# Unsplit fp32 products for the first piece of each block in the last deferred group of the adjacency product

A Trainium2 kernel in raw Bass, reviewed for correctness before it was run.

## The reference

~~~python
import numpy as np
import jax
import jax.numpy as jnp
def _softmax(x, axis=-1):
    return jax.nn.softmax(x, axis=axis)
def _gelu(x):
    return jax.nn.gelu(x, approximate=True)
def _silu(x):
    return jax.nn.silu(x)
def _sigmoid(x):
    return jax.nn.sigmoid(x)
def _layernorm(x, axis=-1, eps=1e-5):
    m = jnp.mean(x, axis=axis, keepdims=True)
    v = jnp.var(x, axis=axis, keepdims=True)
    return (x - m) / jnp.sqrt(v + eps)
def _scatter_add(tgt, idx, src, axis=0):
    return tgt.at[idx].add(src)
def _segment_sum(src, seg, n):
    return jax.ops.segment_sum(src, seg, n)
kernel_name = 'mk_adj_resnorm_d1_adj_128_269211'
def setup_inputs(seed: int = 0):
    np.random.seed(seed)
    _w = jnp.asarray
    def _rec_inputs():
        import jax
        import jax.numpy as jnp
        _gk = jax.random.key(seed)
        x = -9.806e-05 + 1 * jax.random.normal(jax.random.fold_in(_gk, 1), (8192, 128), jnp.float32)
        _a = jax.random.bernoulli(jax.random.fold_in(_gk, 2), 0.00390625, (8192, 8192))
        _a = jnp.logical_or(_a, jnp.eye(8192, dtype=bool))
        _af = _a.astype(jnp.float32)
        _af = _af * jax.random.uniform(jax.random.fold_in(_gk, 3), (8192, 8192), jnp.float32, 0.05, 1)
        adj = _af
        return x, adj
    x, adj = _rec_inputs()
    def _L0_gnn_setup():
        import jax, jax.numpy as jnp
        import numpy as np
        def _lap_mul(A, x):
            d = 1.0 / jnp.sqrt(jnp.sum(A, axis=-1))
            return d[:, None] * (A @ (d[:, None] * x))
        key = jax.random.key(seed)
        k1, k2, k3, k4, k5, k6 = jax.random.split(key, 6)
        N, D_IN, D_OUT = (4096, 128, 128)
        x = jax.random.normal(k1, (N, D_IN), dtype=jnp.float32)
        A = jax.random.uniform(k2, (N, N), dtype=jnp.float32)
        s1 = 1.0 / np.sqrt(D_IN)
        W1 = jax.random.uniform(k3, (D_IN, D_OUT), minval=-s1, maxval=s1, dtype=jnp.float32)
        b1 = jax.random.uniform(k4, (D_OUT,), minval=-s1, maxval=s1, dtype=jnp.float32)
        W2 = jax.random.uniform(k5, (D_IN, D_OUT), minval=-s1, maxval=s1, dtype=jnp.float32)
        b2 = jax.random.uniform(k6, (D_OUT,), minval=-s1, maxval=s1, dtype=jnp.float32)
        return {'x': x, 'A': A, 'W1': W1, 'b1': b1, 'W2': W2, 'b2': b2, 'sigma': 1, 'k': 4}
    _L0_gnn_all = _L0_gnn_setup()
    _L0_gnn_in = {k: v for k, v in _L0_gnn_all.items() if k in ('W1', 'b1', 'W2', 'b2', )}
    del _L0_gnn_all
    return {
        "x": x,
        "adj": adj,
        "L0_gnn_W1": _L0_gnn_in["W1"],
        "L0_gnn_b1": _L0_gnn_in["b1"],
        "L0_gnn_W2": _L0_gnn_in["W2"],
        "L0_gnn_b2": _L0_gnn_in["b2"],
    }
def reference(x, adj, L0_gnn_W1, L0_gnn_b1, L0_gnn_W2, L0_gnn_b2):
    import jax
    import jax.numpy as jnp
    def _L0_gnn_ref(x, A, W1, b1, W2, b2, sigma, k):
        import jax, jax.numpy as jnp
        import numpy as np
        def _lap_mul(A, x):
            d = 1.0 / jnp.sqrt(jnp.sum(A, axis=-1))
            return d[:, None] * (A @ (d[:, None] * x))
        z = _lap_mul(A, x) @ W1 + b1
        z = jax.nn.leaky_relu(z, negative_slope=0.1)
        sq = jnp.sum(z * z, axis=-1)
        d2 = sq[:, None] + sq[None, :] - 2.0 * (z @ z.T)
        d2 = jnp.maximum(d2, 0.0)
        S = jnp.sqrt(d2 + 1e-10)
        S = jnp.exp(-S / (2.0 * sigma))
        order = jnp.argsort(-S, axis=-1)
        ranks = jnp.argsort(order, axis=-1)
        S = jnp.where(ranks < k, S, 0.0)
        A2 = S + A
        out = _lap_mul(A2, x) @ W2 + b2
        return out
    x = _layernorm(x + _L0_gnn_ref(x, adj, L0_gnn_W1, L0_gnn_b1, L0_gnn_W2, L0_gnn_b2, 1, 4), axis=-1)
    return x
_drawn_inputs = setup_inputs
def setup_inputs(seed=0):
    import zlib
    import numpy as np
    out = dict(_drawn_inputs(seed))
    spreads = {}
    factors = {}
    for name, (base, spread) in spreads.items():
        noise = np.random.default_rng([zlib.crc32(name.encode()), seed]).standard_normal(out[name].shape)
        drawn = base * np.exp(spread * noise) if base else spread * noise
        out[name] = jnp.asarray(drawn.astype(out[name].dtype))
    for name, factor in factors.items():
        out[name] = (out[name] * factor).astype(out[name].dtype)
    return out
~~~

## The kernel before

This version passed the check below.

Parts that the change does not touch are left out, as marked.

~~~python
import itertools
import numpy as np
import concourse.bass as bass
from concourse import mybir
from contextlib import ExitStack
F32 = mybir.dt.float32
F32R = mybir.dt.float32r
U32 = mybir.dt.uint32
ALU = mybir.AluOpType
ACT = mybir.ActivationFunctionType
AX = mybir.AxisListType.X
N, D, P = 8192, 128, 128
T = N // P
BC = 512
B = N // BC
TB = BC // P
KNN, TOP = 4, 8
GT = 8
G = T // GT
HB = 9
EC = 2 * BC
NE = N // EC
SQH = B // 2
SLOTS_A, SLOTS_B = 14, 4
SLOTS_2, SLOTS_X = 6, 2
SLOTS_END = (0, 1, 2, 3, SLOTS_2, SLOTS_2 + B // TB)
SLOTS_Y = {16: 2 * B // 4, 17: 3 * B // 4}
X_FROM = {14: 2 * B // 4, 15: 3 * B // 4}
STREAM_END = 12
ORDER_2 = (0, B - 1, B - 2) + tuple(range(1, B - 2))
YB = 7
SUMS_EARLY = 2
STEP_2 = 3
LOW_AT = 10
ROW_BANKS = (2, 0, 3)
DEFER = (0, 1, 2, 3, 4, 4, 4, 3, 1, 0, 0, 0, 0, 0, 0, 0)
AHEAD = 3
RAW_T = 6
BY_POOL = 2
RESTS = 2
LIGHTS, HEAVIES = range(HB), range(HB, B)
LAST = (G - 1) * GT // TB
FIN = (0, 1, 9, 2, 10, 3, 11, 4, 5, 12, 6, 7, 13, 8, 14, 15)
FIN_AT = (24, 30, 36, 42, 49, 56, 62, 69, 75, 82, 89, 96, 103, 110, 116, 129)
OPEN_T, SUM_AFTER, ACC_AT = 6, 4, (9, 20, 40)
SLOT = TB * BC
PT = 2
PIECE = PT * BC
PIECES = GT // PT
RAW, SPLIT, BANKS = 4, 3, 2
FIRST_LOADS, PREP_BACK, PREP_ON = 3, 2, 1
SEEDED = (3, 4, 5, 6, 7, 2)
PLAIN_TILES = 2
ON_POOL = tuple(k for k in range(HB * (GT // 2)) if k % 3 == 2 or 31 <= k)
LN_EPS, D2_EPS, SLOPE = 1e-5, 1e-10, 0.1
C_ID, C_WIN = 0, P
WIN = P + 2 * (SQH - 1)
C_E = C_WIN + WIN
C_MASK = C_E + SQH * P
C_ALL = C_MASK + 2
# ... lines 61 to 103 left out
def build(nc, x, at, W1, b1, W2, b2, consts, out, xs_dram, xh_dram, xl_dram, acc_dram):
# ... lines 105 to 112 left out
    def left(n):
        b, q = one[n]
        if (b, q) not in prod_at:
            return n + 2
        return n + 3 if q < b else B * (q + 1) + AHEAD + 4
    n_slots = SLOTS_A + SLOTS_X + len(SLOTS_Y)
    slot_of, turn_of, before_of, now = [], [], [], [None] * n_slots
    uses = [0] * n_slots
    def next_slot(n, may):
        def free_at(k):
            if now[k] is None:
                return -1
            if n >= n_one and now[k] < n_one and k in X_FROM:
                return n_one + SLOTS_B + 1
            return left(now[k]) if now[k] < n_one else now[k] + 3
        return min((free_at(k), k) for k in may)[1]
    for n in range(n_one + len(two)):
        if n < n_one - STREAM_END:
            k = next_slot(n, [*range(SLOTS_A), *(k for k, b in SLOTS_Y.items() if left(n) <= B * (b + 1)),
                              *(k for k, b in X_FROM.items() if left(n) <= B * b)])
        elif n < n_one:
            k = next_slot(n, SLOTS_END)
        else:
# ... lines 136 to 144 left out
    ctx = ExitStack()
    with ctx:
        top_of = {"next": -(-nc.sbuf_base // 64) * 64}
        def sb(name, shape, dt=F32, at=None):
            if at is None:
                at = top_of["next"]
                top_of["next"] += -(-int(np.prod(shape[1:])) * 4 // 64) * 64
            top_of[name] = at
            return nc.alloc_sbuf_tensor_at(name, shape, dt, offset=at)
        def sem(name):
            return ctx.enter_context(nc.semaphore(name))
        R1 = sb("R1", [P, 2 * N])
        R2 = sb("R2", [P, N])
        ring = sb("ring", [P, SLOTS_B, TB, BC])
        zh = sb("zh", [P, N], F32R)
        zl = sb("zl", [P, N], F32R)
        sqn = sb("sqn", [P, 2, BC], F32R)
        sel = sb("sel", [P, SQH, P], F32R)
        zst = sb("zst", [P, 2, 2, P], F32R)
        ident = sb("ident", [P, P])
        w1 = sb("w1", [P, D])
        w2 = sb("w2", [P, D])
        b1r = sb("b1r", [P, D])
        b2r = sb("b2r", [P, D])
        masks = sb("masks", [P, 2])
        ones = sb("ones", [P, 1])
        rowsum = sb("rowsum", [P, T])
        dsc = sb("dsc", [P, T])
        sq = sb("sq", [P, T])
        d2s = sb("d2s", [P, T])
        sval_t = sb("sval_t", [P, T * KNN])
        tiny = sb("tiny", [P, 5, GT])
        xs = R1[:, 0:N].rearrange("p (t d) -> p t d", d=D)
        cache = sb("cache", [P, SLOTS_A - SLOTS_2, TB, BC], at=top_of["zh"])
        slots_a = [ring[:, k] for k in range(SLOTS_B)]
        slots_a += [R1[:, N + k * SLOT:N + (k + 1) * SLOT].rearrange("p (k c) -> p k c", c=BC) for k in range(2)]
        slots_a += [cache[:, k] for k in range(SLOTS_A - SLOTS_2)]
        slots_a += [R1[:, k * SLOT:(k + 1) * SLOT].rearrange("p (k c) -> p k c", c=BC) for k in (2, 3)]
        slots_a += [R2[:, b * BC:b * BC + SLOT].rearrange("p (k c) -> p k c", c=BC) for b in SLOTS_Y.values()]
        total = R1[:, N + 2 * SLOT:N + 3 * SLOT]
        tmp = R1[:, 2 * N - SLOT:2 * N]
        half = tmp[:, 0:2 * BC]
        part = tmp[:, 3 * BC:4 * BC]
        e_raw = tmp[:, 0:SQH * P]
        y = tmp[:, 0:BC]
        zn = tmp[:, BC:2 * BC].rearrange("p (j d) -> p j d", j=TB)
        window = tmp[:, 2 * BC:2 * BC + WIN]
        junk = tmp[:, 2 * BC + 256:2 * BC + 256 + P]
        z2 = tmp[:, 3 * BC:4 * BC]
        score = [R1[:, 0:N], R1[:, N:2 * N]]
        raw = [ring[:, :].rearrange("p s k c -> p (s k c)")[:, i * PIECE:(i + 1) * PIECE]
               .rearrange("p (k c) -> p k c", k=PT) for i in range(RAW)]
        over = top_of["ring"] + RAW * PIECE * 4
        ah = sb("ah", [P, SPLIT, PT, BC], F32R, at=over)
        al = sb("al", [P, RAW, PT, BC], F32R, at=top_of["ring"])
        xgh = sb("xgh", [P, GT, D], F32R, at=over + SPLIT * PIECE * 4)
        assert over + SPLIT * PIECE * 4 + GT * D * 4 <= top_of["ring"] + SLOTS_B * SLOT * 4
        acc = R2[:, 0:HB * BC]
        sq_row = {c: R2[:, i * EC:(i + 1) * EC].rearrange("p (b c) -> p b c", b=2) for i, c in enumerate(SEEDED[:-1])}
        over_sq = sb("over_sq", [P, 2, 2, BC], at=top_of["sqn"])
        sq_row[SEEDED[-1]] = over_sq[:, :, 1]
        at_ = [max(HB * BC, (len(SEEDED) - 1) * EC)]
        def cut(n):
            at_[0] += n
            return R2[:, at_[0] - n:at_[0]]
        xg = cut(GT * D).rearrange("p (j d) -> p j d", j=GT)
        flush = cut(BC)
        top = cut(GT * TOP).rearrange("p (j m) -> p j m", j=GT)
        place = cut(GT * TOP).bitcast(U32).rearrange("p (j m) -> p j m", j=GT)
        pairs = cut(GT * 2).rearrange("p (j m) -> p j m", j=GT)
        dist = cut(GT * KNN).rearrange("p (j m) -> p j m", j=GT)
        near = cut(GT * KNN).rearrange("p (j m) -> p j m", j=GT)
        sval = sval_t[:, :].rearrange("p (t m) -> p t m", t=T)
        sidx = cut(T * KNN).bitcast(U32).rearrange("p (t m) -> p t m", t=T)
        assert at_[0] + GT * D <= N
        xgl = sb("xgl", [P, GT, D], F32R, at=top_of["R2"] + 4 * at_[0])
        xsh = sb("xsh", [P, T, D], F32R, at=top_of["zh"])
        xsl = sb("xsl", [P, T, D], F32R, at=top_of["zl"])
        over1 = top_of["R1"] + 4 * N
        ah_2 = [sb(f"ah_2{k}", [P, TB, BC], F32R, at=over1 + k * SLOT * 4) for k in range(2)]
        al_2 = [sb(f"al_2{k}", [P, TB, BC], F32R, at=top_of["R1"] + k * SLOT * 4) for k in range(2)]
        x_last = sb("x_last", [P, 2, 2, TB, D], F32R, at=over1 + 2 * SLOT * 4)
        def half_of_xs(part, q):
            if q >= B - 2:
                return x_last[:, q - (B - 2), part]
            return (xsh, xsl)[part][:, q * TB:(q + 1) * TB]
        spare = R2[:, (B - 1) * BC:B * BC]
        raw_t = [R1[:, k * SLOT:(k + 1) * SLOT].rearrange("p (k c) -> p k c", c=BC) for k in range(3)]
        for name, where in (("raw_sq", top_of["sqn"]), ("raw_z", top_of["zl"] + 3 * SLOT * 4),
                            ("raw_ring", top_of["ring"] + 3 * SLOT * 4)):
            raw_t.append(sb(name, [P, TB, BC], at=where)[:, :, :])
        def low_tile(t):
            return xsl[:, t] if t < (G - 2) * GT else xsh[:, t + GT]
        ah_t = [sb(f"ah_t{k}", [P, TB, BC], F32R, at=top_of["ring"] + k * SLOT * 4) for k in range(2)]
        al_t = [sb("al_t0", [P, TB, BC], F32R, at=top_of["ring"] + 2 * SLOT * 4),
                sb("al_t1", [P, TB, BC], F32R, at=top_of["R1"] + 3 * SLOT * 4)]
        bt = [N]
        def cut1(n):
            bt[0] += n
            return R1[:, bt[0] - n:bt[0]]
        gx = [cut1(TB * KNN * D).rearrange("p (j m d) -> p j m d", j=TB, m=KNN) for _ in range(2)]
        gs = [cut1(BC).rearrange("p (j d) -> p j d", j=TB) for _ in range(2)]
# ... lines 247 to 258 left out
        PS = ctx.enter_context(nc.psum_tensor("PS", [P, 8, BC], F32))
# ... lines 260 to 300 left out
        xg_ok = sem("xg_ok")
        s_xg = sem("s_xg")
        s_xg_last = sem("s_xg_last")
        sq_rows = sem("sq_rows")
        sq_row_ok = sem("sq_row_ok")
        seeded = sem("seeded")
        ah_read = sem("ah_read")
        rounded_pool = sem("rounded_pool")
        s_acc = sem("s_acc")
        s_acc_in = [sem(f"s_acc_in{k}") for k in range(len(ACC_AT))]
        ld_b = [sem(f"ld_b{s}") for s in range(RAW)]
        prodb = sem("prodb")
        flushed = sem("flushed")
        s_split = sem("s_split")
        s_xs = [sem(f"s_xs{k}") for k in range(G - 1)]
        ld_t = [sem(f"ld_t{k}") for k in range(RAW_T)]
        rounded = sem("rounded")
        rest = sem("rest")
        idx_ok = sem("idx_ok")
        xgh_ok = sem("xgh_ok")
        xg_first = sem("xg_first")
        d2_ok = sem("d2_ok")
        pool3 = sem("pool3")
        taken = sem("taken")
        recip_ok = sem("recip_ok")
        xg_scaled = sem("xg_scaled")
        rnd_t = sem("rnd_t")
        al_pool = sem("al_pool")
        al_dve = sem("al_dve")
        prod_t = sem("prod_t")
        light_ok = sem("light_ok")
        s_gx = [[sem(f"s_gx{k}_{j}") for j in range(TB)] for k in range(2)]
        wt_ok = sem("wt_ok")
        gs_ok = sem("gs_ok")
        u_ok = sem("u_ok")
        yf_light = sem("yf_light")
        yf_heavy = sem("yf_heavy")
        v_ok = sem("v_ok")
        s_xb = [sem(f"s_xb{k}") for k in range(2)]
        var_ok = sem("var_ok")
        std_ok = sem("std_ok")
        shift_ok = sem("shift_ok")
        out_ok = sem("out_ok")
        s_out = [sem(f"s_out{k}") for k in range(2)]
        block = ctx.enter_context(nc.Block())
        class Link:
            def __init__(self, eng, own, base):
                self.eng, self.own, self.base, self.n = eng, own, base, 0
            def __call__(self, ins):
                self.n += 1
                ins.then_inc(self.own, 1)
                self.eng.wait_ge(self.own, self.base + self.n)
        def hold(eng):
            eng.sem_inc(gate, 1)
        def bcast(ap, n):
            return ap.unsqueeze(len(ap.shape)).to_broadcast(list(ap.shape) + [n])
        def refine(link, eng, r, y0, a, y1):
            link(eng.tensor_tensor(a, y0, y0, ALU.mult))
            link(eng.tensor_tensor(a, a, r, ALU.mult))
            hold(eng)
            link(eng.tensor_scalar(a, a, -0.5, 1.5, ALU.mult, ALU.add))
            link(eng.tensor_tensor(y1, y0, a, ALU.mult))
# ... lines 363 to 383 left out
        CHAIN = 9
        def is_seeded(first, j, c):
            return c in SEEDED and not (first and j < PLAIN_TILES)
        def pair(first, j, c):
            k = c % 2 if first and j == 0 else c % 3
            return PS[:, (0, 2, 6)[k]:(0, 2, 6)[k] + 2]
        def rounds(k):
            return sum(i in ON_POOL for i in range(k))
        def wait_rounded(eng, g, k):
            if k in ON_POOL:
                eng.wait_ge(rounded_pool, rounds(NP) * g + rounds(k) + 1)
            else:
                eng.wait_ge(rounded, (NP - rounds(NP)) * g + k - rounds(k) + 1)
        def is_first(n):
            return isinstance(n, int) and n == 0
        n_light = [sum(b in LIGHTS for b in FIN[:f + 1]) for f in range(B)]
        n_heavy = [f + 1 - n_light[f] for f in range(B)]
# ... lines 401 to 413 left out
                eng.wait_ge(yf_light, n_light[f])
            else:
                eng.wait_ge(yf_heavy, n_heavy[f])
        NP, LATE, LATE_IN, GAP = HB * PIECES, 10, 18, 5
        early, late = NP - LATE, LATE
        turn = [[[] for _ in range(NE)] for _ in range(GT)]
        for k in range(late):
            at_k = (2 * k + 1) * LATE_IN // (2 * late)
            turn[at_k // NE][at_k % NE].append((2, early + k))
        for k in range(early):
            at_k = 2 * NE + GAP + ((k + 1) * ((GT - 2) * NE - GAP) - 1) // early
            turn[at_k // NE][at_k % NE].append((1, k))
        turn_last = [[[bk for bk in cell if bk[0] == 2] for cell in row] for row in turn]
        for k in range(NP):
            at_k = 2 * NE + GAP + ((k + 1) * ((GT - 2) * NE - GAP) - 1) // NP
            turn_last[at_k // NE][at_k % NE].append((1, k))
        def is_last(g):
            return isinstance(g, int) and g == G - 1
        def pieces_at(g, j, c):
            table = turn_last if isinstance(g, int) and g == G - 1 else turn
            return [(back, k) for back, k in table[j][c] if not isinstance(g, int) or g >= back]
        def prepared(at):
            cells = [[[] for _ in range(NE)] for _ in range(GT)]
            for k in range(NP):
                u = at[k - PREP_BACK] + PREP_ON if k >= PREP_BACK else at[NP + k - PREP_BACK] + PREP_ON - GT * NE
                back = 1 + u // (GT * NE)
                cells[u // NE % GT][u % NE].append((back, k))
            return cells
        at_late = {early + k: GT * NE + (2 * k + 1) * LATE_IN // (2 * late) for k in range(late)}
        at_of = {**{k: 2 * NE + GAP + ((k + 1) * ((GT - 2) * NE - GAP) - 1) // early for k in range(early)}, **at_late}
        at_last = {k: 2 * NE + GAP + ((k + 1) * ((GT - 2) * NE - GAP) - 1) // NP for k in range(NP)}
        prep = prepared(at_of)
        prep_last = [[[bk for bk in cell if bk[0] == 2] for cell in row] for row in prep]
        for k in range(NP):
            u = at_last[k - PREP_BACK] + PREP_ON if k >= PREP_BACK else at_late[NP + k - PREP_BACK] + PREP_ON - GT * NE
            u = min(u, GT * NE - 1)
            prep_last[u // NE][u % NE].append((1, k))
        def prepared_at(g, j, c):
            table = prep_last if isinstance(g, int) and g == G - 1 else prep
            return [(back, k) for back, k in table[j][c] if not isinstance(g, int) or g >= back]
        @block.sync
        def _(sp):
            sp.dma_start(ident[:, :], consts[:, C_ID:C_ID + P]).then_inc(s_const, 16)
            sp.dma_start(e_raw, consts[:, C_E:C_E + SQH * P]).then_inc(s_const, 16)
            sp.dma_start(window, consts[:, C_WIN:C_WIN + WIN]).then_inc(s_const, 16)
            sp.dma_start(masks[:, :], consts[:, C_MASK:C_MASK + 2]).then_inc(s_const, 16)
            sp.dma_start(w1[:, :], W1).then_inc(s_const, 16)
            sp.dma_start(w2[:, :], W2).then_inc(s_const, 16)
            sp.dma_start(b1r[:, :], b1.partition_broadcast(P)).then_inc(s_const, 16)
            sp.dma_start(b2r[:, :], b2.partition_broadcast(P)).then_inc(s_const, 16)
            for n, (b, q) in enumerate(one + two):
                m = before_of[n]
                if m is not None and m >= n_one:
                    sp.wait_ge(al_ok, m - n_one + 1)
                elif n >= n_one and slot_of[n] in X_FROM:
                    sp.wait_ge(prod1, len(flat))
                    sp.wait_ge(xl_ok, len(halves))
                elif m is not None:
                    sp.wait_ge(rows_added, (B - 1) * (m // B) + max(m % B, 1))
                    if one[m] in prod_at:
                        sp.wait_ge(prod1, prod_at[one[m]])
                sp.dma_start(slots_a[slot_of[n]], at[b, q]).then_inc(ld_a[slot_of[n]], 16)
                if n < n_one and n % B == B // 2:
                    for k, b_from in X_FROM.items():
# ... lines 478 to 482 left out
            sp.wait_ge(y_ok, B)
            sp.dma_start(xg, x[:, 0:GT]).then_inc(s_xn, 16)
            def group_loads(g, first):
                for k in range(NP):
                    ib, p = k // PIECES, k % PIECES
                    if not first or k >= RAW:
                        sp.wait_ge(prodb, g * NP + (k - RAW + 1))
                    half = p % (TB // PT) * PT
                    src = at[ib, bass.ds(g * (GT // TB) + p // (TB // PT), 1), :, half:half + PT, :]
                    sp.dma_start(raw[k % RAW], src.rearrange("o p k c -> p (o k) c")).then_inc(ld_b[k % RAW], 16)
                    if k == FIRST_LOADS - 1:
                        sp.wait_ge(xg_ok, g + 1)
                        dst = xs_dram[bass.ds(g * GT * P, GT * P)]
                        sp.dma_start(dst.rearrange("(t p) d -> p t d", p=P), xg).then_inc(s_xg, 16)
                        dst = xh_dram[bass.ds(g, 1)].rearrange("o p t d -> p (o t) d")
                        sp.dma_start(dst, xgh[:, :, :].bitcast(F32)).then_inc(s_split, 16)
                        dst = xl_dram[bass.ds(g, 1)].rearrange("o p t d -> p (o t) d")
                        sp.dma_start(dst, xgl[:, :, :].bitcast(F32)).then_inc(s_split, 16)
                        sp.wait_ge(s_xg, 16 * (g + 1))
                        sp.dma_start(xg, x[:, bass.ds((g + 1) * GT, GT)]).then_inc(s_xn, 16)
            group_loads(0, True)
            with sp.Fori(1, G - 1) as g:
                group_loads(g, False)
            def load_t(u):
# ... lines 507 to 509 left out
                elif u >= RAW_T:
                    wait_rest(sp, u - RAW_T)
                sp.dma_start(raw_t[u % RAW_T], at[b, h]).then_inc(ld_t[u % RAW_T], 16)
            def load_xs(g):
                low = g if g < G - 2 else G - 1
# ... lines 515 to 527 left out
            load_t(4)
            sp.wait_ge(prodb, NP * (G - 1))
            load_t(5)
            for u in range(RAW_T, len(tail)):
# ... lines 532 to 543 left out
        def _(pe):
# ... lines 545 to 625 left out
            def scores(g, j, c, first):
# ... lines 627 to 635 left out
                if on_seed:
                    pe.wait_ge(seeded, len(SEEDED) * (GT * g + j - PLAIN_TILES) + c - SEEDED[-1] + 1)
                elif not (first and j == 0):
                    pe.wait_ge(copied, NE * (GT * g + j) + (c - 2 if c >= 3 else (-1, 0, -2)[c]))
                elif c >= 2:
                    pe.wait_ge(copied, c - 1)
                for h in range(2):
                    cc = 2 * c + h
                    bank = pair(first, j, c)[:, h]
                    cols = slice(cc * BC, (cc + 1) * BC)
                    pe.matmul(bank, zst[:, par, 0], zh[:, cols], start=not on_seed, stop=False, skip_group_check=True)
                    pe.matmul(bank, zst[:, par, 0], zl[:, cols], start=False, stop=False, skip_group_check=True)
                    i = pe.matmul(bank, zst[:, par, 1], zh[:, cols], start=False, stop=on_seed, skip_group_check=True)
                if not on_seed:
                    if first and j == 0 and c % (NE // 2) == 0:
                        pe.wait_ge(sqn_ok, 1 + c // (NE // 2))
                    for h in range(2):
                        cc = 2 * c + h
                        i = pe.matmul(pair(first, j, c)[:, h], sel[:, cc % SQH], sqn[:, cc // SQH], start=False,
                                      stop=True, skip_group_check=True)
                i.then_inc(gram, 1)
            def squares_row(i):
                c = SEEDED[i]
                before = [k for k in range(i) if SEEDED[k] % 3 == c % 3]
                if before:
                    pe.wait_ge(sq_row_ok, before[-1] + 1)
                else:
                    pe.wait_ge(copied, PLAIN_TILES * NE)
                for h in range(2):
                    cc = 2 * c + h
                    m = pe.matmul(pair(False, 0, c)[:, h], sel[:, cc % SQH], sqn[:, cc // SQH], start=True, stop=True)
                m.then_inc(sq_rows, 1)
            def piece(g, k):
                if k:
                    second_half(g, k - 1)
                ib, p, s = k // PIECES, k % PIECES, k % SPLIT
                bank = PS[:, 4 + ib % BANKS]
                if p == 0:
                    if not (isinstance(g, int) and g == 0 and ib < BANKS):
                        pe.wait_ge(flushed, HB * g + max(ib - BANKS + 1, 0))
                if ib == 0 and p < 2:
                    pe.wait_ge((xg_first, xg_ok)[p], g + 1)
                wait_rounded(pe, g, k)
                for kk in range(PT):
                    t = p * PT + kk
                    pe.matmul(bank, xgh[:, t], ah[:, s, kk], start=p == 0 and kk == 0, stop=False)
                    i = pe.matmul(bank, xgl[:, t], ah[:, s, kk], start=False, stop=False)
                i.then_inc(ah_read, 1)
                if k == NP - 1:
                    second_half(g, k)
            def second_half(g, k):
                ib, p = k // PIECES, k % PIECES
                pe.wait_ge(rest, NP * g + k + 1)
                for kk in range(PT):
                    i = pe.matmul(PS[:, 4 + ib % BANKS], xgh[:, p * PT + kk], al[:, k % RAW, kk], start=False,
                                  stop=p == PIECES - 1 and kk == PT - 1)
                i.then_inc(prodb, 1)
            def group_pe(g):
                for j in range(GT):
                    for c in range(NE):
                        scores(g, j, c, is_first(g))
                        if is_first(g) and (j, c) == (0, 0):
# ... lines 698 to 705 left out
                        if is_first(g) and (j, c) == (PLAIN_TILES - 1, NE - 1):
                            for i in range(len(SEEDED)):
                                squares_row(i)
                        for back, k in pieces_at(g, j, c):
                            piece(g - back, k)
            pe.wait_ge(y_saved, B)
            for g in (0, 1, 2):
# ... lines 713 to 718 left out
            def quad(u):
                b, h = tail[u]
                light = b in LIGHTS
                bank = PS[:, 2 + b % 2] if light else PS[:, (b - HB) % 2]
                first, last = h == (LAST if light else 0), h == B - 1
                if first and light and b >= 2:
# ... lines 725 to 774 left out
        def _(act):
# ... lines 776 to 844 left out
            def round_piece(g, k):
                turns = (NP // RAW) * g + k // RAW + 1
                n = NP * g + k
                act.wait_ge(ld_b[k % RAW], 16 * turns)
                if not (isinstance(g, int) and n < SPLIT):
                    act.wait_ge(ah_read, n - SPLIT + 1)
                    act.wait_ge(rest, n - SPLIT + 1)
                act.activation(ah[:, k % SPLIT], raw[k % RAW], ACT.Copy).then_inc(rounded, 1)
            def flush_unit(g, ib):
                act.wait_ge(prodb, PIECES * (HB * g + ib + 1))
                if not (isinstance(g, int) and g == 0 and ib == 0):
                    act.wait_ge(s_acc, 16 * (HB * g + ib))
                act.activation(flush, PS[:, 4 + ib % BANKS], ACT.Copy).then_inc(flushed, 1)
            def copy_squares(i):
                act.wait_ge(y_ok, B)
                act.wait_ge(sq_rows, i + 1)
                act.activation(sq_row[SEEDED[i]], pair(False, 0, SEEDED[i]), ACT.Copy).then_inc(sq_row_ok, 1)
            def seed(c):
                act.activation(pair(False, 0, c), sq_row[c], ACT.Copy).then_inc(seeded, 1)
            def group_act(g):
                first = isinstance(g, int) and g == 0
                for j in range(GT):
                    for c in range(NE):
# ... lines 868 to 878 left out
                            for i in range(len(SEEDED)):
                                copy_squares(i)
                            act.wait_ge(sq_row_ok, len(SEEDED))
                            seed(SEEDED[-1])
                        if first and (j, c) == (0, 0):
                            z_split(B - 2)
                            z_squares(B - 1)
                        if first and (j, c) == (0, 1):
                            z_split(B - 1)
                        if not first and (j, c) == (1, 3):
                            s_of_distances(g - 1)
                        if not first and (j, c) == (1, 6):
                            root_of_sums(g - 1)
                        if c + 3 in SEEDED and not (first and j < PLAIN_TILES):
                            act.wait_ge(copied, NE * (GT * g + j) + c + 1)
                            seed(c + 3)
                        last = is_last(g) and j == GT - 1
                        if c == SEEDED[-1] + 3 and not (first and j < PLAIN_TILES) and not last:
                            act.wait_ge(copied, NE * (GT * g + j) + c + 1)
                            seed(SEEDED[-1])
                        for back, k in prepared_at(g, j, c):
                            if k not in ON_POOL:
                                round_piece(g - back, k)
                        if (j, c) == (2, 3) and not (isinstance(g, int) and g < 2):
                            flush_unit(g - 2, HB - 1)
                        for back, k in pieces_at(g, j, c):
                            if k and k % PIECES == 0:
                                flush_unit(g - back, k // PIECES - 1)
            group_act(0)
            for g in (1, 2):
                group_act(g)
            with act.Fori(3, G - 1) as g:
                group_act(g)
            group_act(G - 1)
            flush_unit(G - 2, HB - 1)
            act.wait_ge(prodb, NP * (G - 1))
            def round_t(u):
                act.wait_ge(ld_t[u % RAW_T], 16 * (u // RAW_T + 1))
                wait_halves_free(act, u)
                act.activation(ah_t[place_of[u] % 2][:, :, :], raw_t[u % RAW_T], ACT.Copy).then_inc(rnd_t, 1)
            def load_xb(f):
                if f >= 2:
                    act.wait_ge(out_ok, f - 1)
# ... lines 922 to 974 left out
        def _(pool):
# ... lines 976 to 982 left out
            def add_unit(g, ib):
# ... lines 984 to 987 left out
                else:
                    pool.dma_start(acc_dram[ib], flush, accum_op=ALU.add).then_inc(s_acc, 16)
            def rest_of_piece(g, k):
                n = NP * g + k
                if k in ON_POOL:
                    pool.wait_ge(ld_b[k % RAW], 16 * ((NP // RAW) * g + k // RAW + 1))
                    hold(pool)
                    if not (isinstance(g, int) and n < SPLIT):
                        pool.wait_ge(ah_read, n - SPLIT + 1)
                        hold(pool)
                        pool.wait_ge(rest, n - SPLIT + 1)
                        hold(pool)
                    pool.tensor_copy(ah[:, k % SPLIT], raw[k % RAW]).then_inc(rounded_pool, 1)
                wait_rounded(pool, g, k)
                pool.tensor_tensor(al[:, k % RAW], raw[k % RAW], ah[:, k % SPLIT].bitcast(F32), ALU.subtract)\
                    .then_inc(rest, 1)
            def take_first(g):
                if not is_first(g):
# ... lines 1006 to 1036 left out
            def scale_of_rows(g):
# ... lines 1038 to 1043 left out
                assert 4 + lk.n == CHAIN
                pool.sem_inc(d2_ok, 1)
            def scale_xg(g):
                pool.wait_ge(s_xn, 16 * (g + 1))
                hold(pool)
                pool.wait_ge(d2_ok, g + 1)
                hold(pool)
                pool.tensor_tensor(xg, xg, bcast(tiny[:, 4], D), ALU.mult).then_inc(xg_scaled, 1)
            def high_of_xg(g):
                if not is_first(g):
                    pool.wait_ge(prodb, NP * g)
                    hold(pool)
                    pool.wait_ge(s_split, 32 * g)
                    hold(pool)
                pool.wait_ge(xg_scaled, g + 1)
                hold(pool)
                pool.tensor_copy(xgh[:, 0:PT], xg[:, 0:PT]).then_inc(xgh_ok, 1)
                pool.wait_ge(xgh_ok, 2 * g + 1)
                hold(pool)
                pool.tensor_tensor(xgl[:, 0:PT], xg[:, 0:PT], xgh[:, 0:PT].bitcast(F32), ALU.subtract)\
                    .then_inc(xg_first, 1)
                pool.tensor_copy(xgh[:, PT:GT], xg[:, PT:GT]).then_inc(xgh_ok, 1)
            def low_of_xg(g):
                pool.wait_ge(xgh_ok, 2 * g + 2)
                hold(pool)
                pool.tensor_tensor(xgl[:, PT:GT], xg[:, PT:GT], xgh[:, PT:GT].bitcast(F32), ALU.subtract)\
                    .then_inc(xg_ok, 1)
            def group_pool(g):
                first = isinstance(g, int) and g == 0
                for j in range(GT):
                    if j < GT - 1:
                        stationary(g, j + 1, first)
                    elif not (isinstance(g, int) and g == G - 1):
                        stationary(g + 1, 0, False)
                    for c in range(NE):
                        if not first and (j, c) == (1, 1):
                            take_others(g - 1)
                        if not first and (j, c) == (1, 4):
                            near_sums(g - 1)
                        if not first and (j, c) == (2, 0):
                            scale_of_rows(g - 1)
                        if (j, c) == (3, 0) and not is_last(g):
                            take_first(g)
                        if not first and (j, c) == (2, 0):
                            scale_xg(g - 1)
                        if not first and (j, c) == (2, 2):
                            high_of_xg(g - 1)
                        if not first and (j, c) == (2, 2):
                            low_of_xg(g - 1)
                        if (j, c) == (2, 3) and not (isinstance(g, int) and g < 2):
                            add_unit(g - 2, HB - 1)
                        for back, k in prepared_at(g, j, c):
                            rest_of_piece(g - back, k)
                        for back, k in pieces_at(g, j, c):
                            if k and k % PIECES == 0:
                                add_unit(g - back, k // PIECES - 1)
            pool.wait_ge(z2_ok, 2 + GT // TB)
            pool.wait_ge(zl_ok, 2 + GT // TB)
            stationary(0, 0, True)
            group_pool(0)
            for g in (1, 2):
                group_pool(g)
            with pool.Fori(3, G - 1) as g:
                group_pool(g)
            group_pool(G - 1)
            add_unit(G - 2, HB - 1)
            for u in range(BY_POOL):
                pool.wait_ge(rnd_t, u + 1)
                pool.tensor_tensor(al_t[u % 2][:, :, :], raw_t[u % RAW_T], ah_t[u % 2][:, :, :].bitcast(F32),
                                   ALU.subtract).then_inc(al_pool, 1)
            pool.wait_ge(xg_ok, G)
            dst = xs_dram[(G - 1) * GT * P:G * GT * P]
            pool.dma_start(dst.rearrange("(t p) d -> p t d", p=P), xg).then_inc(s_xg_last, 16)
            pool.wait_ge(idx_ok, G)
            pool.wait_ge(s_xg, 16 * (G - 1))
# ... lines 1119 to 1129 left out
        def _(v):
# ... lines 1131 to 1134 left out
            link(v.tensor_copy(sel[:, :, :].rearrange("p k m -> p (k m)"), e_raw))
            v.sem_inc(const_ok, 1)
            def add_quad(b, i):
                n = B * b + i
# ... lines 1139 to 1284 left out
            def scale_last_xg(g):
                v.wait_ge(s_xn, 16 * (g + 1))
                v.tensor_tensor(xg, xg, bcast(tiny[:, 4], D), ALU.mult).then_inc(xg_ok, 1)
            def group_dve(g):
                for j in range(GT):
# ... lines 1290 to 1373 left out
def kernel(x, adj, L0_gnn_W1, L0_gnn_b1, L0_gnn_W2, L0_gnn_b2):
# ... lines 1375 to 1385 left out
    ins = {k: nc.dram_tensor(k, a.shape, F32, kind="ExternalInput").ap() for k, a in arrays.items()}
    out = nc.dram_tensor("out", (P, T, D), F32, kind="ExternalOutput").ap()
    xs_dram = nc.dram_tensor("xs_dram", (N, D), F32, kind="Internal").ap()
    xh_dram, xl_dram = (nc.dram_tensor(n, (G, P, GT, D), F32, kind="Internal").ap() for n in ("xh_dram", "xl_dram"))
    acc_dram = nc.dram_tensor("acc_dram", (HB, P, BC), F32, kind="Internal").ap()
# ... lines 1391 to 1394 left out
~~~

## The change

The products of group `G - 2` all run inside the last group, where ACT and Pool must round and split every adjacency piece as well as do their other work. For every piece with `k % PIECES == 0` the change skips the high/low split and multiplies the raw fp32 adjacency by an fp32 copy of the scaled rows, `x_plain`. That copy lies over `w1` and `b1r`, which are finished by then and are now allocated side by side. Plain semaphore increments stand in for the skipped rounding and rest steps, so the counts of the other pieces do not change.

~~~diff
--- before.py
+++ after.py
@@ -162,10 +162,10 @@
         sel = sb("sel", [P, SQH, P], F32R)
         zst = sb("zst", [P, 2, 2, P], F32R)
         ident = sb("ident", [P, P])
         w1 = sb("w1", [P, D])
+        b1r = sb("b1r", [P, D])
         w2 = sb("w2", [P, D])
-        b1r = sb("b1r", [P, D])
         b2r = sb("b2r", [P, D])
         masks = sb("masks", [P, 2])
         ones = sb("ones", [P, 1])
         rowsum = sb("rowsum", [P, T])
@@ -196,8 +196,10 @@
                .rearrange("p (k c) -> p k c", k=PT) for i in range(RAW)]
         over = top_of["ring"] + RAW * PIECE * 4
         ah = sb("ah", [P, SPLIT, PT, BC], F32R, at=over)
         al = sb("al", [P, RAW, PT, BC], F32R, at=top_of["ring"])
+        x_plain = sb("x_plain", [P, PT, D], at=top_of["w1"])
+        assert top_of["b1r"] == top_of["w1"] + D * 4
         xgh = sb("xgh", [P, GT, D], F32R, at=over + SPLIT * PIECE * 4)
         assert over + SPLIT * PIECE * 4 + GT * D * 4 <= top_of["ring"] + SLOTS_B * SLOT * 4
         acc = R2[:, 0:HB * BC]
         sq_row = {c: R2[:, i * EC:(i + 1) * EC].rearrange("p (b c) -> p b c", b=2) for i, c in enumerate(SEEDED[:-1])}
@@ -318,8 +320,9 @@
         rest = sem("rest")
         idx_ok = sem("idx_ok")
         xgh_ok = sem("xgh_ok")
         xg_first = sem("xg_first")
+        x_plain_ok = sem("x_plain_ok")
         d2_ok = sem("d2_ok")
         pool3 = sem("pool3")
         taken = sem("taken")
         recip_ok = sem("recip_ok")
@@ -431,8 +434,10 @@
             return isinstance(g, int) and g == G - 1
         def pieces_at(g, j, c):
             table = turn_last if isinstance(g, int) and g == G - 1 else turn
             return [(back, k) for back, k in table[j][c] if not isinstance(g, int) or g >= back]
+        def is_plain(g, k):
+            return isinstance(g, int) and g == G - 2 and k % PIECES == 0
         def prepared(at):
             cells = [[[] for _ in range(NE)] for _ in range(GT)]
             for k in range(NP):
                 u = at[k - PREP_BACK] + PREP_ON if k >= PREP_BACK else at[NP + k - PREP_BACK] + PREP_ON - GT * NE
@@ -665,15 +670,22 @@
                     cc = 2 * c + h
                     m = pe.matmul(pair(False, 0, c)[:, h], sel[:, cc % SQH], sqn[:, cc // SQH], start=True, stop=True)
                 m.then_inc(sq_rows, 1)
             def piece(g, k):
-                if k:
+                if k and not is_plain(g, k - 1):
                     second_half(g, k - 1)
                 ib, p, s = k // PIECES, k % PIECES, k % SPLIT
                 bank = PS[:, 4 + ib % BANKS]
                 if p == 0:
                     if not (isinstance(g, int) and g == 0 and ib < BANKS):
                         pe.wait_ge(flushed, HB * g + max(ib - BANKS + 1, 0))
+                if is_plain(g, k):
+                    pe.wait_ge(x_plain_ok, 1)
+                    pe.wait_ge(ld_b[k % RAW], 16 * ((NP // RAW) * g + k // RAW + 1))
+                    for kk in range(PT):
+                        i = pe.matmul(bank, x_plain[:, kk], raw[k % RAW][:, kk], start=kk == 0, stop=False)
+                        i.then_inc((ah_read, prodb)[kk], 1)
+                    return
                 if ib == 0 and p < 2:
                     pe.wait_ge((xg_first, xg_ok)[p], g + 1)
                 wait_rounded(pe, g, k)
                 for kk in range(PT):
@@ -896,9 +908,11 @@
                         if c == SEEDED[-1] + 3 and not (first and j < PLAIN_TILES) and not last:
                             act.wait_ge(copied, NE * (GT * g + j) + c + 1)
                             seed(SEEDED[-1])
                         for back, k in prepared_at(g, j, c):
-                            if k not in ON_POOL:
+                            if k not in ON_POOL and is_plain(g - back, k):
+                                act.sem_inc(rounded, 1)
+                            elif k not in ON_POOL:
                                 round_piece(g - back, k)
                         if (j, c) == (2, 3) and not (isinstance(g, int) and g < 2):
                             flush_unit(g - 2, HB - 1)
                         for back, k in pieces_at(g, j, c):
@@ -1089,12 +1103,21 @@
                         if not first and (j, c) == (2, 2):
                             high_of_xg(g - 1)
                         if not first and (j, c) == (2, 2):
                             low_of_xg(g - 1)
+                        if is_last(g) and (j, c) == (2, 2):
+                            pool.tensor_copy(x_plain[:, :, :], xg[:, 0:PT]).then_inc(x_plain_ok, 1)
                         if (j, c) == (2, 3) and not (isinstance(g, int) and g < 2):
                             add_unit(g - 2, HB - 1)
                         for back, k in prepared_at(g, j, c):
-                            rest_of_piece(g - back, k)
+                            if is_plain(g - back, k):
+                                pool.sem_inc(rest, 1)
+                                hold(pool)
+                                if k in ON_POOL:
+                                    pool.sem_inc(rounded_pool, 1)
+                                    hold(pool)
+                            else:
+                                rest_of_piece(g - back, k)
                         for back, k in pieces_at(g, j, c):
                             if k and k % PIECES == 0:
                                 add_unit(g - back, k // PIECES - 1)
             pool.wait_ge(z2_ok, 2 + GT // TB)
~~~

## The check

The check is the build for the chip, then a run in the instruction-level simulator with its race detector on. The run must end, and the outputs must be finite and agree with the reference within bounds. The ways it can end:

A. it passes
B. a data race: two accesses to the same memory (SBUF, PSUM or DRAM) that nothing orders, a PSUM bank conflict among them
C. a semaphore race: a wait that different increments can meet, or an increment or clear that is not ordered with a wait and can change what the wait sees
D. deadlock or hang: instructions wait on each other for ever, whether the build finds the cycle, the simulator stops, or the run times out
E. NaN or inf turns up in an output or on the way
F. wrong values: finite, but they differ from the reference by more than the check allows
G. a read of memory that was never written or still holds another tile's data, or an access out of bounds
H. the build refuses the kernel: no space, an operand or instruction that the hardware rules do not allow, or a check of the builder such as low-precision accumulation
I. the chip stops the program with an error

## The review, before the run

**Which trips change.** `is_plain` needs an integer `g == 6`. Group 6 is prepared and multiplied only inside group 7: `turn_last` and `prep_last` give all 36 pieces `back` 1. The dynamic loops of PE, ACT and Pool stop at `g = 6` and there handle groups 4 and 5. The plain pieces are k = 0, 4, ..., 32.

**Counts, safe.**
- `prodb`: piece 4 first emits `second_half(3)`, then its own increment, and piece 5 skips `second_half(4)`. That is one increment per piece, in order. Piece 35 is not plain, so the last `second_half` remains.
- `ah_read`: the kk = 0 matmul increments it once.
- `rounded`, `rounded_pool` and `rest`: each skipped step is replaced by one `sem_inc`.

**Raw ring, safe.** Plain pieces always use `raw[0]`. PE waits for `ld_b[0] >= 16 * (9*6 + k//4 + 1)`. SP refills the slot only after `prodb`, which the second plain matmul raises. `al` lies over `raw`, but no rest step runs for a plain piece.

**PSUM, safe.** The `flushed` wait stays ahead of the plain branch. `start=kk == 0` opens the bank, and the later f32r matmuls add to it.

**Storage of `x_plain`, safe.** It takes 2 × 128 × 4 = 1024 bytes, exactly `w1` plus `b1r`, and the new assertion holds. Both belong to the first layer, seven groups earlier, with many waits between. Numerics improve if anything.

**Progress, safe.** PE first needs `x_plain_ok` at step 22, cell (2,6). Pool issues the copy at (2,2), and it depends on nothing that piece 0 produces.

**Pure increments, doubtful.** Pool's rest step for k = 3 falls at step 24 and the bare `pool.sem_inc(rest, 1)` for k = 4 at step 25, with no wait between them. The Trainium skill's PSUM page says a sequencer instruction's increment may fire while the preceding engine instruction is still running. `rest >= 220`, meant for k = 3, could then be met by k = 4's increment. ACT's `rounded` steps for k = 3 and k = 4 fall at the same two steps. A detector that treats one engine's increments as ordered would stay silent. This point also comes later than the next one.

**`xg`, the place that deserves the least trust.** Before the change, the last Pool reader of `xg` was `low_of_xg`, whose subtraction raises `xg_ok`. That semaphore is the release. SP in `group_loads(6)` at k = 2 does the following:
1. `sp.wait_ge(xg_ok, g + 1)`, that is 7.
2. It stores `xg` to `xs_dram`, raising `s_xg`.
3. `sp.wait_ge(s_xg, 16 * (g + 1))`.
4. `sp.dma_start(xg, x[:, bass.ds((g + 1) * GT, GT)])`, which overwrites all of `xg` with group 7's rows.

The new line `pool.tensor_copy(x_plain[:, :, :], xg[:, 0:PT]).then_inc(x_plain_ok, 1)` stands after `low_of_xg(6)`, hence after the release. Its completion raises only `x_plain_ok`, and only PE waits on that. SP's earlier waits at k = 0..2 are `prodb >= 213..215`, products of group 5, which say nothing about the copy.

Pool's program order places the copy after the subtraction. It does not place the copy's end before SP's DMA. The read of `xg[:, 0:PT]` and the DMA write of the same bytes are therefore unordered, a write after read with no edge.

In time the copy of 256 elements per partition probably finishes first, because a store and its completion lie between. The DMA page puts a transfer's fixed cost near 2 µs. Values would then come out right, but a detector that follows semaphores should still report the pair. Taking the copy before the instruction that raises `xg_ok`, with that release covering it, or making SP wait on `x_plain_ok` before the last reload would close it.

The reload should come a few steps after step 18, probably before the doubtful increments at step 25.

Chances: A 0.17, B 0.66, C 0.09, D 0.02, E 0.01, F 0.02, G 0.01, H 0.02, I 0.00.

Forecast: B

## The result

The version failed with a data race.

~~~text
RaceCondition: Single-core race (core 0)
WRITE(R2_50) without proper synchronization with prior op READ(R2_50) which is Pool instruction #625, but this WRITE is only synchronized with Pool instructions through #624. The current op is SDMA packets on HWDGE queue of SP (qSPDynamicHW) engines 0,1,2,3,4,5,6,7,8,9,10,11,12,13,14,15 (#625 on engine 0).
Prior Instruction I-15080 :  PL TensorCopy out=[dt.float32@x_plain_73_set:[[256, 128], [1, 256]]] in=[dt.float32@R2_50_set+5120:[[8192, 128], [1, 256]]]  update:S[x_plain_ok]++1
Current Instruction I-1099 :  SP DMACopy out=[dt.float32@R2_50_set+5120:[[8192, 128], [1, 1024]], R64[SP_bcreg0_lo:SP_bcreg0_hi]] in=[dt.float32@x_set:R[SP_tmp_1097][[8192, 128], [1, 1024]], R64[SP_bcreg0_lo:SP_bcreg0_hi]] queue=qSPDynamicHW mode=Copy oob_is_err=True cce_op=AluOpType.bypass single_packet=False ant_dge_precooked=True  update:S[s_xn]+=16
~~~

## The repair

A later version passed the same check. Against the failing version:

~~~diff
--- before.py
+++ after.py
@@ -191,18 +191,19 @@
         window = tmp[:, 2 * BC:2 * BC + WIN]
         junk = tmp[:, 2 * BC + 256:2 * BC + 256 + P]
         z2 = tmp[:, 3 * BC:4 * BC]
         score = [R1[:, 0:N], R1[:, N:2 * N]]
         raw = [ring[:, :].rearrange("p s k c -> p (s k c)")[:, i * PIECE:(i + 1) * PIECE]
                .rearrange("p (k c) -> p k c", k=PT) for i in range(RAW)]
         over = top_of["ring"] + RAW * PIECE * 4
         ah = sb("ah", [P, SPLIT, PT, BC], F32R, at=over)
         al = sb("al", [P, RAW, PT, BC], F32R, at=top_of["ring"])
+        passed = sb("passed", [P, 4])
         x_plain = sb("x_plain", [P, PT, D], at=top_of["w1"])
         assert top_of["b1r"] == top_of["w1"] + D * 4
         xgh = sb("xgh", [P, GT, D], F32R, at=over + SPLIT * PIECE * 4)
         assert over + SPLIT * PIECE * 4 + GT * D * 4 <= top_of["ring"] + SLOTS_B * SLOT * 4
         acc = R2[:, 0:HB * BC]
         sq_row = {c: R2[:, i * EC:(i + 1) * EC].rearrange("p (b c) -> p b c", b=2) for i, c in enumerate(SEEDED[:-1])}
         over_sq = sb("over_sq", [P, 2, 2, BC], at=top_of["sqn"])
         sq_row[SEEDED[-1]] = over_sq[:, :, 1]
         at_ = [max(HB * BC, (len(SEEDED) - 1) * EC)]
@@ -904,19 +905,19 @@
                         if c + 3 in SEEDED and not (first and j < PLAIN_TILES):
                             act.wait_ge(copied, NE * (GT * g + j) + c + 1)
                             seed(c + 3)
                         last = is_last(g) and j == GT - 1
                         if c == SEEDED[-1] + 3 and not (first and j < PLAIN_TILES) and not last:
                             act.wait_ge(copied, NE * (GT * g + j) + c + 1)
                             seed(SEEDED[-1])
                         for back, k in prepared_at(g, j, c):
                             if k not in ON_POOL and is_plain(g - back, k):
-                                act.sem_inc(rounded, 1)
+                                act.activation(passed[:, 0:1], ones[:, :], ACT.Copy).then_inc(rounded, 1)
                             elif k not in ON_POOL:
                                 round_piece(g - back, k)
                         if (j, c) == (2, 3) and not (isinstance(g, int) and g < 2):
                             flush_unit(g - 2, HB - 1)
                         for back, k in pieces_at(g, j, c):
                             if k and k % PIECES == 0:
                                 flush_unit(g - back, k // PIECES - 1)
             group_act(0)
             for g in (1, 2):
@@ -1096,31 +1097,29 @@
                             near_sums(g - 1)
                         if not first and (j, c) == (2, 0):
                             scale_of_rows(g - 1)
                         if (j, c) == (3, 0) and not is_last(g):
                             take_first(g)
                         if not first and (j, c) == (2, 0):
                             scale_xg(g - 1)
                         if not first and (j, c) == (2, 2):
                             high_of_xg(g - 1)
+                        if is_last(g) and (j, c) == (2, 2):
+                            pool.tensor_copy(x_plain[:, :, :], xg[:, 0:PT]).then_inc(x_plain_ok, 1)
                         if not first and (j, c) == (2, 2):
                             low_of_xg(g - 1)
-                        if is_last(g) and (j, c) == (2, 2):
-                            pool.tensor_copy(x_plain[:, :, :], xg[:, 0:PT]).then_inc(x_plain_ok, 1)
                         if (j, c) == (2, 3) and not (isinstance(g, int) and g < 2):
                             add_unit(g - 2, HB - 1)
                         for back, k in prepared_at(g, j, c):
                             if is_plain(g - back, k):
-                                pool.sem_inc(rest, 1)
-                                hold(pool)
                                 if k in ON_POOL:
-                                    pool.sem_inc(rounded_pool, 1)
-                                    hold(pool)
+                                    pool.tensor_copy(passed[:, 1:2], ones[:, :]).then_inc(rounded_pool, 1)
+                                pool.tensor_copy(passed[:, 2:3], ones[:, :]).then_inc(rest, 1)
                             else:
                                 rest_of_piece(g - back, k)
                         for back, k in pieces_at(g, j, c):
                             if k and k % PIECES == 0:
                                 add_unit(g - back, k // PIECES - 1)
             pool.wait_ge(z2_ok, 2 + GT // TB)
             pool.wait_ge(zl_ok, 2 + GT // TB)
             stationary(0, 0, True)
             group_pool(0)
~~~

## Which parts matter

Each of these was run through the same check:

- only the part of the repair at lines 200 to 200 (from `x_plain = sb("x_plain", [P, PT, D], at=top_of["w1"])`) of the failing version: failed with a data race, as before
- only the part of the repair at lines 1105 to 1108 (from `if not first and (j, c) == (2, 2):`) of the failing version: failed with a semaphore race ("SemaphoreRace: Pool (I-15101) increments semaphore 206:rest from 220 to 221 and is not ordered after PE (I-7931)'s wait for it >= 219, which can be met by Pool (I-15094) (incremented it to 219) and also by this update: on hardware the wait may pass after either.")
- the repair without its part at lines 913 to 913 (from `act.sem_inc(rounded, 1)`) of the failing version: failed with a semaphore race ("SemaphoreRace: Activation (I-12802) increments semaphore 205:rounded from 137 to 138 and is not ordered after Pool (I-15156)'s wait for it >= 137, which can be met by Activation (I-12799) (incremented it to 137) and also by this update: on hardware the wait may pass after either.")
- the repair without its part at lines 1105 to 1108 (from `if not first and (j, c) == (2, 2):`) of the failing version: failed with a data race, as before
- the repair without its part at lines 1113 to 1117 (from `pool.sem_inc(rest, 1)`) of the failing version: failed with a semaphore race ("SemaphoreRace: Pool (I-15102) increments semaphore 206:rest from 220 to 221 and is not ordered after PE (I-7932)'s wait for it >= 219, which can be met by Pool (I-15095) (incremented it to 219) and also by this update: on hardware the wait may pass after either.")

## Why

**The fault that fired.** The tool's write is an SP DMA into `R2` at element 5120, 1024 elements per partition, updating `s_xn`. That region is `xg`: the cuts in `R2` start at `max(HB * BC, (len(SEEDED) - 1) * EC)` = max(4608, 5120), and `xg` takes 8 × 128 elements. The prior read is the new line `pool.tensor_copy(x_plain[:, :, :], xg[:, 0:PT]).then_inc(x_plain_ok, 1)`.

The release of `xg` is `xg_ok`, raised by the subtraction in `low_of_xg`. The order of events around group 6's rows is this:
1. In group 7's code Pool runs `high_of_xg(6)` and `low_of_xg(6)`; the latter raises `xg_ok` to 7.
2. Pool then runs the new copy, which raises only `x_plain_ok`. Of the code shown, only PE waits on that.
3. SP, on the loop's last trip (g = 6), passes `sp.wait_ge(xg_ok, g + 1)`, stores `xg`, waits on `s_xg`, and reloads `xg` with group 7's rows.

SP therefore knows of Pool work up to the subtraction, #624, and not of the copy, #625, as the message says. Before the change nothing on Pool, in the code shown, read `xg` between the release and that reload.

**Two faults behind it.** The moved copy alone (lines 1105 to 1108) removes the data race, and the run then stops on a semaphore race on `rest`. With NP = 36, `rest` for group 6 counts 216 + k + 1. The step from 220 to 221 is thus plain piece 4's bare `pool.sem_inc(rest, 1)`, and the wait for 219 is `second_half(6, 2)`. If the bare increment lands before the steps of pieces 2 and 3 complete, it supplies the 219 itself, and PE may read `al` for piece 2 before it is written.

`rounded` has the same defect. Fifteen of the 36 pieces round on Pool, so the count for group 6 is 126 + k − `rounds(k)` + 1. Piece 15 gives 137 and piece 16 gives 138. The bare `act.sem_inc(rounded, 1)` of plain piece 16 can meet Pool's wait for piece 15.

**What the repair does.**
- Moving the copy ahead of `low_of_xg` cures the data race. The later subtraction's `xg_ok` covers the copy, since Pool's cores each work in order and an instruction completes only when all eight are done. Without this part the data race returns.
- Replacing the bare increments by tiny copies into `passed`, with the increment attached, puts each increment behind the engine's earlier work. The run without line 913 fails on `rounded`. The run without lines 1113 to 1117 fails on `rest`. This removes the early increment itself, so it is a cure and not a silencing.
- The `passed` tensor is only the target of those copies; added alone, it leaves the data race as it was.

**Not settled.** No run isolates the bare `rounded_pool` increments, or the swapped order of `rounded_pool` and `rest`. Why the `rounded` report names piece 16 and not the earlier plain piece 4 is not shown. Whether the failing version's values would have been right is not shown either.

## On a chip

The data race could put group 7's unscaled rows into part of `x_plain`, but SP's store and its completion lie between the release and the reload, and the Trainium skill's DMA page puts a transfer's fixed cost near 2 µs, so a short copy would usually finish first; no run on a chip is shown. The bare increments are the likelier harm: the Trainium skill's PSUM page says an increment on a sequencer instruction may fire while earlier engine work is still in flight, so PE could read `al`, or Pool `ah`, before it is written.

## The review in hindsight

The forecast was right, and one step decided it: the review named `low_of_xg`'s subtraction as the release of `xg`, saw the new copy placed after it, and followed SP to the reload in `group_loads(6)`. It also offered the move that the repair made.

Three points were weaker, and one was not confirmed. "`rounded`, `rounded_pool` and `rest`: each skipped step is replaced by one `sem_inc`" was listed as safe because the totals agree, though a total says nothing of when an increment lands; the later doubtful paragraph partly took this back. That paragraph then hedged that "A detector that treats one engine's increments as ordered would stay silent", and the partial runs show that it did not. It put the `rounded` steps "at the same two steps", those of pieces 3 and 4; the code does place them there, but the tool named 137 and 138, which belong to pieces 15 and 16.

The other remedy, "making SP wait on `x_plain_ok` before the last reload", does not fit the loop as it stands. The reload sits in the body shared by trips 1 to 6. The first trip would wait for a copy that Pool issues only in group 7, after `scale_xg(6)`, which needs the reload of SP's trip 5 (not run).

## What to carry to other kernels

When a new reader is added to a buffer, find the semaphore that releases the buffer and check that it cannot be raised before the reader has finished; a reader placed later on the same engine is not covered by that release. When work is skipped and a bare semaphore increment stands in for it, matching totals are not enough where a wait can be met before all the increments have landed: the increment must also be unable to land before earlier increments of that semaphore that come from engine instructions. The repair attached it to an engine instruction in the queue that carries the earlier increments; check that both are in one queue that completes in order. After the first race is removed, check again, because others may stand behind it.
